# A change to a kernel

A Trainium2 kernel in Tile for eight cores. Each change is traced through the code before it is run; then its result is given, and at the end why.

## The reference

~~~python
import numpy as np
import jax
import jax.numpy as jnp
def _softmax(x, axis=-1):
    return jax.nn.softmax(x, axis=axis)
def _gelu(x):
    return jax.nn.gelu(x, approximate=True)
def _silu(x):
    return jax.nn.silu(x)
def _sigmoid(x):
    return jax.nn.sigmoid(x)
def _layernorm(x, axis=-1, eps=1e-05):
    m = jnp.mean(x, axis=axis, keepdims=True)
    v = jnp.var(x, axis=axis, keepdims=True)
    return (x - m) / jnp.sqrt(v + eps)
def _scatter_add(tgt, idx, src, axis=0):
    return tgt.at[idx].add(src)
def _segment_sum(src, seg, n):
    return jax.ops.segment_sum(src, seg, n)
kernel_name = 'mk_flamingo_gated_d1_seqx_r4_7b8cae'
def setup_float32(seed: int=0):
    np.random.seed(seed)
    _w = jnp.asarray
    def _rec_inputs():
        import jax
        import jax.numpy as jnp
        _rk = jax.random.key(0)
        x = 7.22e-05 + 1 * jax.random.normal(jax.random.fold_in(_rk, 1), (4, 512, 512), jnp.float32)
        _lenS = 512 - jax.random.randint(jax.random.fold_in(_rk, 7), (4,), 0, max(1, 512 // 4) + 1, jnp.int32)
        _lenS2 = 512 - jax.random.randint(jax.random.fold_in(_rk, 8), (4,), 0, max(1, 512 // 4) + 1, jnp.int32)
        _ctx_1024P = jax.random.normal(jax.random.fold_in(_rk, 11), (4, 16, 256), jnp.float32)
        _ctx_1024c = jax.random.dirichlet(jax.random.fold_in(_rk, 511), 0.3 * jnp.ones((16,), jnp.float32), (4, 512))
        _ctx_1024t = jnp.einsum('bsk,bkd->bsd', _ctx_1024c, _ctx_1024P)
        _ctx_1024t = _ctx_1024t * jax.lax.rsqrt(jnp.mean(jnp.square(_ctx_1024t)) + 1e-12) * 0.953939
        ctx_1024 = 2.81802e-05 + 1.00001 * (_ctx_1024t + 0.3 * jax.random.normal(jax.random.fold_in(_rk, 611), (4, 512, 256), jnp.float32))
        _g = jax.random.normal(jax.random.fold_in(_rk, 9001), (2, 1), jnp.float32)
        _g = jnp.sign(_g) * jnp.maximum(jnp.abs(_g), 1.0) + (_g == 0) * 1.0
        g_xattn = _g[0]
        g_ffn = _g[1]
        return (x, ctx_1024, g_xattn, g_ffn)
    x, ctx_1024, g_xattn, g_ffn = _rec_inputs()
    def _L0_xattn_setup():
        import jax, jax.numpy as jnp
        import numpy as np
        key = jax.random.key(0)
        ks = jax.random.split(key, 6)
        B, L, N, C, D = (8, 128, 512, 256, 128)
        return {'teacher_logits': jax.random.normal(ks[0], (B, L, N), dtype=jnp.float32), 'teacher_features': jax.random.normal(ks[1], (B, N, C), dtype=jnp.float32), 'Wq': jax.random.normal(ks[2], (D, C), dtype=jnp.float32) * (1.0 / np.sqrt(C)), 'bq': jnp.zeros((D,), dtype=jnp.float32), 'Wk': jax.random.normal(ks[3], (D, C), dtype=jnp.float32) * (1.0 / np.sqrt(C)), 'bk': jnp.zeros((D,), dtype=jnp.float32)}
    _L0_xattn_all = _L0_xattn_setup()
    _L0_xattn_in = {k: v for k, v in _L0_xattn_all.items() if k in ('Wq', 'bq', 'Wk', 'bk')}
    del _L0_xattn_all
    def _L0_ffn_setup():
        import jax, jax.numpy as jnp
        import numpy as np
        D_IN = 512
        D_OUT = 512
        EPS = 1e-05
        key = jax.random.key(0)
        k_x, k_w = jax.random.split(key)
        x = jax.random.normal(k_x, (8, 512, D_IN), dtype=jnp.float32)
        weight = jax.random.normal(k_w, (D_OUT, D_IN), dtype=jnp.float32)
        gamma = jnp.ones((D_OUT,), dtype=jnp.float32)
        beta = jnp.zeros((D_OUT,), dtype=jnp.float32)
        ln_weight = jnp.ones((D_IN,), dtype=jnp.float32)
        ln_bias = jnp.zeros((D_IN,), dtype=jnp.float32)
        return {'x': x, 'weight': weight, 'gamma': gamma, 'beta': beta, 'ln_weight': ln_weight, 'ln_bias': ln_bias}
    _L0_ffn_all = _L0_ffn_setup()
    _L0_ffn_in = {k: v for k, v in _L0_ffn_all.items() if k in ('weight', 'gamma', 'beta', 'ln_weight', 'ln_bias')}
    del _L0_ffn_all
    return {'x': x, 'ctx_1024': ctx_1024, 'g_xattn': g_xattn, 'g_ffn': g_ffn, 'L0_xattn_Wq': _L0_xattn_in['Wq'], 'L0_xattn_bq': _L0_xattn_in['bq'], 'L0_xattn_Wk': _L0_xattn_in['Wk'], 'L0_xattn_bk': _L0_xattn_in['bk'], 'L0_ffn_weight': _L0_ffn_in['weight'], 'L0_ffn_gamma': _L0_ffn_in['gamma'], 'L0_ffn_beta': _L0_ffn_in['beta'], 'L0_ffn_ln_weight': _L0_ffn_in['ln_weight'], 'L0_ffn_ln_bias': _L0_ffn_in['ln_bias']}
def reference_float32(x, ctx_1024, g_xattn, g_ffn, L0_xattn_Wq, L0_xattn_bq, L0_xattn_Wk, L0_xattn_bk, L0_ffn_weight, L0_ffn_gamma, L0_ffn_beta, L0_ffn_ln_weight, L0_ffn_ln_bias):
    import jax
    import jax.numpy as jnp
    def _L0_xattn_ref(teacher_logits, teacher_features, Wq, bq, Wk, bk):
        import jax, jax.numpy as jnp
        import numpy as np
        query = jnp.einsum('bnc,dc->bnd', teacher_features, Wq) + bq
        key = jnp.einsum('bnc,dc->bnd', teacher_features, Wk) + bk
        energy = jnp.einsum('bnd,bmd->bnm', query, key)
        attention = jax.nn.softmax(energy, axis=-1)
        x_m = jnp.einsum('bln,bmn->blm', teacher_logits, attention)
        return x_m
    def _L0_ffn_ref(x, weight, gamma, beta, ln_weight, ln_bias):
        import jax, jax.numpy as jnp
        import numpy as np
        D_IN = 512
        D_OUT = 512
        EPS = 1e-05
        mean = jnp.mean(x, axis=-1, keepdims=True)
        var = jnp.mean(jnp.square(x - mean), axis=-1, keepdims=True)
        xn = (x - mean) * jax.lax.rsqrt(var + EPS) * ln_weight + ln_bias
        quant_w = jnp.sign(weight)
        scale = jnp.max(jnp.abs(weight))
        out = jnp.einsum('bsk,ok->bso', xn, quant_w)
        return out * scale * gamma + beta
    x = x + jnp.tanh(g_xattn[0]) * _L0_xattn_ref(_layernorm(x, axis=-1), ctx_1024, L0_xattn_Wq, L0_xattn_bq, L0_xattn_Wk, L0_xattn_bk)
    x = x + jnp.tanh(g_ffn[0]) * _L0_ffn_ref(_layernorm(x, axis=-1), L0_ffn_weight, L0_ffn_gamma, L0_ffn_beta, L0_ffn_ln_weight, L0_ffn_ln_bias)
    return x
_drawn_inputs = setup_float32
def setup_float32(seed=0):
    import zlib
    import numpy as np
    out = dict(_drawn_inputs(seed))
    spreads = {'L0_xattn_bq': (0.0, 0.1),
     'L0_xattn_bk': (0.0, 0.1),
     'L0_ffn_gamma': (1.0, 0.2),
     'L0_ffn_beta': (0.0, 0.1),
     'L0_ffn_ln_weight': (1.0, 0.2),
     'L0_ffn_ln_bias': (0.0, 0.1)}
    factors = {}
    for name, (base, spread) in spreads.items():
        noise = np.random.default_rng([zlib.crc32(name.encode()), seed]).standard_normal(out[name].shape)
        drawn = base * np.exp(spread * noise) if base else spread * noise
        out[name] = jnp.asarray(drawn.astype(out[name].dtype))
    for name, factor in factors.items():
        out[name] = (out[name] * factor).astype(out[name].dtype)
    return out
def setup_inputs():
    return {k: jnp.asarray(v).astype(jnp.bfloat16) for k, v in setup_float32(0).items()}
def reference(**inputs):
    out = reference_float32(**{k: v.astype(jnp.float32) for k, v in inputs.items()})
    return jax.tree.map(lambda v: v.astype(jnp.bfloat16), out)
~~~

## The kernel

This version passes the check below.

~~~python
from contextlib import ExitStack
import concourse.bass as bass
from concourse import mybir
from concourse.kernels.custom_comms.operand import get_peer_info
from concourse.libnrt import PhysicalAddress
from concourse.replica_groups import logical_to_physical_core_id
F32 = mybir.dt.float32
BF = mybir.dt.bfloat16
ACT = mybir.ActivationFunctionType
ALU = mybir.AluOpType
AX = mybir.AxisListType
ET = mybir.EngineType
P = 128
EPS = 1e-5
def input_shard_spec():
    return {
        "x": (("core_a", "core_b"), "hbm", None),
        "ctx_1024": (("core_a", "core_b"), None, None),
        "L0_ffn_weight": (("core_b", "hbm"), None),
        "L0_ffn_gamma": (("core_b", "hbm"),),
    }
def bits(m):
    return bin(m).count("1")
def four(mask, k):
    assert mask == 0xFFFF
    return 0xF << (4 * k)
class Arm:
    def __init__(self, arm):
        self.r = arm.logical % 8
        self.h = self.r % 2
        base = arm.logical - self.r
        self.pas = [PhysicalAddress.from_phys(logical_to_physical_core_id(base + q)) for q in range(8)]
        self.pa = arm.pa
    def to(self, q):
        return get_peer_info(self.pa, self.pas[q])
    def mask(self, src, dst):
        return get_peer_info(self.pas[src], self.pas[dst]).peer_dma_mask
def kernel(tc, ins, outs):
    nc = tc.nc
    x = ins["x"][0]
    ctx = ins["ctx_1024"][0]
    out = outs[0]
    with ExitStack() as es:
        sb = es.enter_context(tc.sbuf_pool(name="sb", bufs=1))
        ps = es.enter_context(tc.psum_pool(name="ps", bufs=8))
        es.enter_context(tc.manual_schedule())
        def pst(shape=None, dt=F32):
            return ps.tile(shape or [P, 512], dt, name="pt", tag="pt")
        def t(shape, dt, name):
            return sb.tile(shape, dt, name=name)
        ctx_sb = t([P, 4, 256], BF, "ctx_sb")
        wq_sb = t([P, 256], BF, "wq_sb")
        wk_sb = t([P, 256], BF, "wk_sb")
        x_sb = t([P, 2, 512], BF, "x_sb")
        w_sb = t([P, 512], BF, "w_sb")
        bq_sb = t([P, 1], BF, "bq_sb")
        gam = t([P, 1], BF, "gam")
        lnr = t([8, P], BF, "lnr")
        crow = t([3, 512], BF, "crow")
        g2 = t([P, 2], BF, "g2")
        nc.gpsimd.dma_start(out=wk_sb[:], in_=ins["L0_xattn_Wk"][:, :])
        nc.scalar.preload_act_table(ACT.Exp)
        zero = t([P, 512], BF, "zero")
        nc.vector.memset(zero[:], 0.0)
        ident = t([P, P], BF, "ident")
        nc.gpsimd.memset(ident[:], 0.0)
        nc.gpsimd.affine_select(
            out=ident[:], in_=ident[:], compare_op=ALU.not_equal, fill=1.0, base=0,
            pattern=[[-1, P]], channel_multiplier=1,
        )
        nc.gpsimd.dma_start(out=bq_sb[:], in_=ins["L0_xattn_bq"][:].rearrange("(p o) -> p o", o=1))
        nc.gpsimd.dma_start(out=g2[:, 0:1], in_=ins["g_xattn"][:].partition_broadcast(P))
        nc.gpsimd.dma_start(out=g2[:, 1:2], in_=ins["g_ffn"][:].partition_broadcast(P))
        nc.gpsimd.dma_start(out=gam[:], in_=ins["L0_ffn_gamma"][:].rearrange("(p o) -> p o", o=1))
        for a in tc.SwitchCoreId([ET.SP], n=128):
            h = Arm(a).h
            hs = (h, 1 - h)
            def load_ctx(s):
                nc.sync.dma_start(
                    out=ctx_sb[:, 2 * s : 2 * s + 2],
                    in_=ctx[hs[s] * 256 : hs[s] * 256 + 256, :].rearrange("(j p) c -> p j c", p=P),
                )
            def load_x(i, s):
                nc.sync.dma_start(
                    out=x_sb[:, i, s * 256 : s * 256 + 256],
                    in_=x[i * P : (i + 1) * P, hs[s] * 256 : hs[s] * 256 + 256],
                )
            load_ctx(0)
            nc.sync.dma_start(out=wq_sb[:], in_=ins["L0_xattn_Wq"][:, :])
            load_ctx(1)
            load_x(0, 0)
            load_x(0, 1)
            nc.sync.dma_start(out=w_sb[:], in_=ins["L0_ffn_weight"][:, :])
            for k, nm in enumerate(("L0_ffn_ln_weight", "L0_ffn_ln_bias")):
                for s in range(2):
                    nc.sync.dma_start(
                        out=lnr[4 * k + 2 * s : 4 * k + 2 * s + 2, :],
                        in_=ins[nm][hs[s] * 256 : hs[s] * 256 + 256].rearrange("(c p) -> c p", p=P),
                    )
            load_x(1, 0)
            load_x(1, 1)
            for s in range(2):
                nc.sync.dma_start(
                    out=crow[2:3, s * 256 : s * 256 + 256],
                    in_=ins["L0_ffn_beta"][hs[s] * 256 : hs[s] * 256 + 256].rearrange("(o c) -> o c", o=1),
                )
        ones_b = t([P, P], BF, "ones_b")
        nc.vector.memset(ones_b[:], 1.0)
        mhalf = t([P, 1], F32, "mhalf")
        nc.vector.memset(mhalf[:], -0.5)
        z3 = t([1, 3], BF, "z3")
        nc.vector.memset(z3[:], 0.0)
        dm3 = t([P, 2, 3], BF, "dm3")
        nc.vector.memset(dm3[:], 0.0)
        slab = t([P, 512], BF, "slab")
        wmax = t([P, 2], BF, "wmax")
        WM = t([P, 4, 2], BF, "WM")
        WT = t([P, 4, 512], BF, "WT")
        aown = [t([P, 4, P], BF, f"aown{i}") for i in range(2)]
        aoth = [t([P, 4, P], BF, f"aoth{i}") for i in range(2)]
        mine = [t([P, 512], BF, f"mine{i}") for i in range(2)]
        gath = [[t([P, 2, 512], BF, f"gath{i}_{q}") for q in range(4)] for i in range(2)]
        shared = [WT[:], WM[:], aoth[0][:], aoth[1][:]] + [gath[i][q][:] for i in range(2) for q in range(4)]
        cc = es.enter_context(tc.collective(replica_groups=[list(range(8))], shared_outs=shared, sems=24))
        sW, sA, sO, lW, lA, lO = cc.sems[0], cc.sems[1:3], cc.sems[3:17], cc.sems[17], cc.sems[18:20], cc.sems[20:22]
        sM, lM = cc.sems[22:24]
        warm = pst()
        def keep_warm(n):
            for _ in range(n):
                nc.tensor.matmul(warm[:], lhsT=zero[:, :P], rhs=zero[:], start=True, stop=True)
        tg = t([P, 2], F32, "tg")
        xc = t([P, 2, 512], BF, "xc")
        xs = t([P, 2, 512], BF, "xs")
        xsT = [t([P, 4, P], BF, f"xsT{i}") for i in range(2)]
        st = t([P, 2, 2, 6], F32, "st")
        mv = t([P, 2, 2], F32, "mv")
        ve = t([P, 2], F32, "ve")
        rs = t([P, 2], F32, "rs")
        def x_half(i, s):
            nc.vector.bn_stats(st[:, i, s], x_sb[:, i, s * 256 : s * 256 + 256])
        def x_stats(i):
            nc.vector.bn_aggr(mv[:, i], st[:, i])
            nc.vector.tensor_scalar(
                out=ve[:, i : i + 1], in0=mv[:, i, 1:2], scalar1=EPS, scalar2=None, op0=ALU.add
            )
            nc.gpsimd.tensor_tensor(out=rs[:, i : i + 1], in0=ve[:, i : i + 1], in1=mhalf[:], op=ALU.pow)
        def x_centre(i):
            nc.vector.tensor_scalar(
                out=xc[:, i], in0=x_sb[:, i], scalar1=mv[:, i, 0:1], scalar2=None, op0=ALU.subtract
            )
        def x_scale(i):
            nc.vector.tensor_scalar(
                out=rs[:, i : i + 1], in0=rs[:, i : i + 1], scalar1=tg[:, 0:1], scalar2=None, op0=ALU.mult
            )
            nc.vector.tensor_scalar(
                out=xs[:, i], in0=x_sb[:, i], scalar1=mv[:, i, 0:1], scalar2=rs[:, i : i + 1],
                op0=ALU.subtract, op1=ALU.mult,
            )
        def x_transpose(i):
            px = pst([P, 4, P], BF)
            for c in range(4):
                nc.tensor.transpose(px[:, c, :], xs[:, i, c * P : (c + 1) * P], ident[:])
            return px
        ctxT = t([P, 2, 4, P], BF, "ctxT")
        def ctx_transposes(s):
            pc = pst([P, 2, 2, P], BF)
            for c in range(2):
                for j in range(2):
                    nc.tensor.transpose(pc[:, c, j, :], ctx_sb[:, 2 * s + j, c * P : (c + 1) * P], ident[:])
            return pc
        keep_warm(4)
        pc = ctx_transposes(0)
        nc.vector.tensor_copy(ctxT[:, :, 0:2], pc[:])
        M = t([P, 2, 256], BF, "M")
        u = t([P, 2], F32, "u")
        pM = [pst([P, 256]), pst([P, 258])]
        for c in range(2):
            nc.tensor.matmul(pM[c][:, 0:256], lhsT=wq_sb[:, c * P : (c + 1) * P], rhs=wk_sb[:], start=True, stop=True)
        for c in range(2):
            nc.tensor.matmul(
                pM[1][:, 256 + c : 257 + c], lhsT=wk_sb[:, c * P : (c + 1) * P], rhs=bq_sb[:], start=True, stop=True
            )
        nc.vector.tensor_copy(M[:, 0], pM[0][:])
        nc.scalar.copy(M[:, 1], pM[1][:, 0:256])
        nc.scalar.copy(u[:], pM[1][:, 256:258])
        pc = ctx_transposes(1)
        nc.vector.tensor_copy(ctxT[:, :, 2:4], pc[:])
        nc.scalar.activation(out=tg[:], in_=g2[:], func=ACT.Tanh)
        nc.scalar.activation(out=z3[:, 2:3], in_=g2[0:1, 1:2], func=ACT.Tanh)
        GT = t([P, 2, 256], BF, "GT")
        pG = [pst([P, 2, P]), pst([P, 2, P])]
        for k in range(2):
            for c in range(2):
                nc.tensor.matmul(
                    pG[k][:], lhsT=M[:, c, k * P : (k + 1) * P], rhs=ctxT[:, c, 0:2], start=c == 0, stop=c == 1
                )
        keep_warm(1)
        x_half(0, 0)
        x_half(0, 1)
        nc.scalar.activation(out=GT[:, 0], in_=pG[0][:].rearrange("c j p -> c (j p)"), func=ACT.Identity, bias=u[:, 0:1])
        nc.vector.tensor_scalar(
            out=GT[:, 1], in0=pG[1][:].rearrange("c j p -> c (j p)"), scalar1=u[:, 1:2], scalar2=None, op0=ALU.add
        )
        x_stats(0)
        p_sb = t([P, 2, 512], BF, "p_sb")
        nmax = t([P, 2], F32, "nmax")
        ssum = t([P, 2], F32, "ssum")
        rsum = t([P, 2], F32, "rsum")
        diag = t([P, 2, P], BF, "diag")
        pe = []
        for i in range(2):
            pe.append(pst())
            for c in range(2):
                nc.tensor.matmul(
                    pe[i][:], lhsT=GT[:, c, i * P : (i + 1) * P], rhs=ctxT[:, c], start=c == 0, stop=c == 1
                )
        def row_max(i):
            nc.vector.tensor_reduce(out=nmax[:, i : i + 1], in_=pe[i][:], axis=AX.X, op=ALU.max, negate=True)
        def row_exp(i):
            nc.scalar.activation(
                out=p_sb[:, i, :], in_=pe[i][:], func=ACT.Exp, bias=nmax[:, i : i + 1], accum_out=ssum[:, i : i + 1]
            )
        def row_diag(i):
            nc.vector.reciprocal(rsum[:, i : i + 1], ssum[:, i : i + 1])
            nc.vector.tensor_scalar(
                out=diag[:, i, :], in0=ident[:], scalar1=rsum[:, i : i + 1], scalar2=None, op0=ALU.mult
            )
        def att_transpose(i, cs, pa):
            for c in cs:
                nc.tensor.matmul(
                    pa[:, c - cs[0], :], lhsT=p_sb[:, i, c * P : (c + 1) * P], rhs=diag[:, i], start=True, stop=True
                )
        sg = t([P, 512], BF, "sg")
        gs = t([P, 1], F32, "gs")
        gdiag = t([P, P], BF, "gdiag")
        nc.scalar.activation(out=sg[:], in_=w_sb[:], func=ACT.Sign)
        nc.gpsimd.tensor_tensor(out=gs[:], in0=gam[:], in1=tg[:, 1:2], op=ALU.mult)
        nc.gpsimd.tensor_scalar(
            out=gdiag[:], in0=ident[:], scalar1=gs[:, 0:1], scalar2=1.0, op0=ALU.mult, op1=ALU.mult
        )
        def w_max(k):
            nc.vector.tensor_reduce(
                out=wmax[:, k : k + 1], in_=w_sb[:, k * 256 : k * 256 + 256], axis=AX.X, op=ALU.max,
                apply_absolute_value=True,
            )
        x_scale(0)
        row_max(0)
        row_max(1)
        px = x_transpose(0)
        pl = pst([P, 8], BF)
        nc.tensor.transpose(pl[:], lnr[:], ident[0:8, 0:8])
        pf = pst([P, 4, P])
        for c in range(4):
            nc.tensor.matmul(pf[:, c, :], lhsT=sg[:, c * P : (c + 1) * P], rhs=gdiag[:], start=True, stop=True)
        keep_warm(4)
        nc.scalar.copy(slab[:], pf[:].rearrange("k c o -> k (c o)"))
        row_exp(0)
        row_exp(1)
        lnc = t([P, 8], F32, "lnc")
        lncb = t([P, 2, 4], BF, "lncb")
        nc.vector.tensor_copy(xsT[0][:], px[:])
        nc.vector.tensor_copy(lnc[:], pl[:])
        nc.vector.tensor_copy(lncb[:].rearrange("p a c -> p (a c)"), pl[:])
        def die_send(src, dst_of, sem, local):
            for a in tc.SwitchCoreId([ET.Pool], n=128):
                m = Arm(a)
                tr = []
                for k in range(4):
                    q = m.r // 4 * 4 + k
                    i = m.to(q)
                    to = dst_of((m.r % 4 + 2 * (q % 2)) % 4)
                    dst = lambda ap: bass.Dst(ap, rid=i.peer_routing_id, pnc=i.peer_pid, write_sem=sem.sem)
                    n = src.shape[-1]
                    if q % 2 == 0 or n != 512:
                        pieces = [([src], [dst(to)])]
                    else:
                        pieces = [
                            ([src[:, 0:256]], [dst(to[:, 256:512])]),
                            ([src[:, 256:512]], [dst(to[:, 0:256])]),
                        ]
                    tr.append(bass.RemoteDMATransfer(dma_engine_mask=four(i.peer_dma_mask, k), pieces=pieces))
                cc.remote_dma_fused(tr, local_sem=local)
        die_send(slab[:], lambda j: WT[:, j], sW, lW)
        row_diag(0)
        w_max(0)
        row_diag(1)
        x_centre(0)
        w_max(1)
        def att_send(s):
            for a in tc.SwitchCoreId([ET.Pool], n=128):
                m = Arm(a)
                i = m.to(m.r ^ 1)
                cc.remote_dma(
                    aoth[s][:], aown[s][:], remote_sem=sA[s], pid=i.peer_pid, routing_id=i.peer_routing_id,
                    dma_engine_mask=i.peer_dma_mask, local_sem=lA[s],
                )
        pa = pst([P, 4, P])
        att_transpose(0, range(4), pa)
        nc.scalar.copy(aown[0][:], pa[:])
        att_send(0)
        die_send(wmax[:], lambda j: WM[:, j], sM, lM)
        keep_warm(1)
        pa = [pst([P, 2, P]), pst([P, 2, P])]
        for g in range(2):
            att_transpose(1, range(2 * g, 2 * g + 2), pa[g])
        nc.scalar.copy(aown[1][:, 0:2], pa[0][:])
        nc.vector.tensor_copy(aown[1][:, 2:4], pa[1][:])
        att_send(1)
        att = aown + aoth
        x1T = [t([P, 4, P], BF, f"x1T{i}") for i in range(2)]
        x1b = [t([P, 512], F32, f"x1b{i}") for i in range(2)]
        st2 = t([P, 2, 2, 6], F32, "st2")
        mv2 = t([P, 2, 2], F32, "mv2")
        r2 = t([P, 2], F32, "r2")
        dmr = t([3, 2, P], BF, "dmr")
        z3r = t([3, P], BF, "z3r")
        is2 = t([P, 1], F32, "is2")
        pp = [[None, None], [None, None]]
        pff = [None, None]
        def nch(c, k):
            return k if c < 2 else (k + 2) % 4
        def wchunk(c):
            return WT[:, :, c * P : (c + 1) * P]
        def x1T_chunk(i, c):
            pt = pst([P, P])
            for k in range(4):
                nc.tensor.matmul(pt[:], lhsT=att[c][:, nch(c, k)], rhs=xsT[i][:, k], start=k == 0, stop=False)
            nc.tensor.matmul(pt[:], lhsT=xc[:, i, c * P : (c + 1) * P], rhs=ident[:], start=False, stop=True)
            if c % 2 == 0:
                nc.vector.tensor_scalar(
                    out=x1T[i][:, c], in0=pt[:], scalar1=lnc[:, c : c + 1], scalar2=None, op0=ALU.mult
                )
            else:
                nc.scalar.activation(out=x1T[i][:, c], in_=pt[:], func=ACT.Copy, scale=lnc[:, c : c + 1])
        def x1_start(i, s):
            pp[i][s] = pst([P, 2, P])
            nc.tensor.matmul(
                pp[i][s][:].rearrange("l c m -> l (c m)"), lhsT=ident[:], rhs=x_sb[:, i, s * 256 : s * 256 + 256],
                start=True, stop=False,
            )
        def x1_chunk(i, c):
            s = c // 2
            for k in range(4):
                nc.tensor.matmul(
                    pp[i][s][:, c % 2], lhsT=xsT[i][:, k], rhs=att[c][:, nch(c, k)], start=False,
                    stop=c % 2 == 1 and k == 3,
                )
            if c % 2 == 1:
                nc.vector.bn_stats(st2[:, i, s], pp[i][s][:].rearrange("l c m -> l (c m)"))
        def ffn_chunk(i, c):
            if c == 0:
                pff[i] = pst([P, 4, P])
            nc.tensor.matmul(pff[i][:], lhsT=x1T[i][:, c], rhs=wchunk(c), start=c == 0, stop=False)
        def stats(i):
            nc.vector.bn_aggr(mv2[:, i], st2[:, i])
            nc.vector.tensor_scalar(
                out=r2[:, i : i + 1], in0=mv2[:, i, 1:2], scalar1=EPS * EPS / (1 + EPS), scalar2=is2[:, 0:1],
                op0=ALU.add, op1=ALU.mult,
            )
            nc.vector.tensor_tensor(out=dm3[:, i, 0:1], in0=mv[:, i, 0:1], in1=mv2[:, i, 0:1], op=ALU.subtract)
            nc.gpsimd.tensor_tensor(out=r2[:, i : i + 1], in0=r2[:, i : i + 1], in1=mhalf[:], op=ALU.pow)
        def mean_row(i):
            pd = pst([3, P])
            nc.tensor.matmul(pd[:], lhsT=dm3[:, i], rhs=ident[:], start=True, stop=True)
            nc.scalar.copy(dmr[:, i], pd[:])
        def residual(i, s):
            o = pp[i][s][:].rearrange("l c m -> l (c m)")
            cols = slice(s * 256, s * 256 + 256)
            nc.tensor.matmul(o, lhsT=z3r[:], rhs=crow[:, cols], start=False, stop=True, skip_group_check=True)
            nc.scalar.copy(x1b[i][:, cols], o)
        def finish(i):
            pf2 = pff[i][:].rearrange("l j o -> l (j o)")
            nc.tensor.matmul(pf2, lhsT=dmr[:, i], rhs=crow[:], start=False, stop=True)
            nc.vector.scalar_tensor_tensor(
                out=mine[i][:], in0=pf2, scalar=r2[:, i : i + 1], in1=x1b[i][:], op0=ALU.mult, op1=ALU.add
            )
        def send_stage(i):
            for a in tc.SwitchCoreId([ET.Pool, ET.SP], n=128):
                m = Arm(a)
                if m.r:
                    n = m.to(0)
                    dst = lambda ap: bass.Dst(
                        ap, rid=n.peer_routing_id, pnc=n.peer_pid, write_sem=sO[7 * i + m.r - 1].sem
                    )
                    g = gath[i][m.r // 2][:, m.r % 2]
                    if m.h == 0:
                        pieces = [([mine[i][:]], [dst(g)])]
                    else:
                        pieces = [
                            ([mine[i][:, 0:256]], [dst(g[:, 256:512])]),
                            ([mine[i][:, 256:512]], [dst(g[:, 0:256])]),
                        ]
                    cc.remote_dma_fused(
                        [bass.RemoteDMATransfer(dma_engine_mask=n.peer_dma_mask, pieces=pieces)], local_sem=lO[i]
                    )
                    if i:
                        for k in range(2):
                            cc.wait_inc(
                                lO[k], bits(n.peer_dma_mask), acquire_for_writing=[mine[k][:]], block_collective=True
                            )
                else:
                    ov = out.rearrange("b (h i p) m -> i p (b h) m", h=2, i=2)
                    nc.sync.dma_start(out=ov[i, :, 0], in_=mine[i][:])
                    for k in range(4):
                        for q in (2 * k, 2 * k + 1):
                            if q:
                                cc.wait_inc(
                                    sO[7 * i + q - 1], bits(m.mask(q, 0)), acquire=[gath[i][k][:, q % 2]]
                                )
                        if k:
                            nc.sync.dma_start(out=ov[i, :, 2 * k : 2 * k + 2], in_=gath[i][k][:])
                        else:
                            nc.sync.dma_start(out=ov[i, :, 1], in_=gath[i][k][:, 1])
        cc.wait_inc(sW, 16, acquire=[WT[:]])
        cc.wait_inc(sM, 16, acquire=[WM[:]])
        cc.wait_inc(sA[0], 16, acquire=[aoth[0][:]])
        cc.wait_inc(sA[1], 16, acquire=[aoth[1][:]])
        x1_start(0, 0)
        x1_start(0, 1)
        x1T_chunk(0, 0)
        x1_chunk(0, 0)
        x1T_chunk(0, 1)
        x1_chunk(0, 1)
        pcs = pst([2, 4, P])
        for c in range(4):
            nc.tensor.matmul(pcs[:], lhsT=lncb[:, :, c], rhs=wchunk(c), start=c == 0, stop=c == 3)
        x_half(1, 0)
        x_half(1, 1)
        x_stats(1)
        wm = t([P, 1], BF, "wm")
        nc.vector.tensor_reduce(out=wm[:], in_=WM[:], axis=AX.XY, op=ALU.max)
        pm = pst([1, P], BF)
        nc.tensor.transpose(pm[:], wm[:], ident[:])
        ffn_chunk(0, 0)
        nc.vector.tensor_reduce(out=z3[:, 1:2], in_=pm[:], axis=AX.X, op=ALU.max)
        nc.scalar.copy(crow[0:2, :], pcs[:].rearrange("l j o -> l (j o)"))
        x1T_chunk(0, 2)
        x1_chunk(0, 2)
        ps2 = pst([P, 1])
        nc.tensor.matmul(ps2[:], lhsT=ones_b[0:1, :], rhs=z3[:, 1:2], start=True, stop=True)
        pz = pst([3, P])
        nc.tensor.matmul(pz[:], lhsT=z3[:], rhs=ones_b[0:1, :], start=True, stop=True)
        sc = t([P, 1], F32, "sc")
        sc2 = t([P, 1], F32, "sc2")
        nc.vector.tensor_copy(sc[:], ps2[:])
        nc.vector.tensor_scalar(
            out=sc2[:], in0=sc[:], scalar1=sc[:, 0:1], scalar2=1.0 / (1 + EPS), op0=ALU.mult, op1=ALU.mult
        )
        nc.vector.reciprocal(is2[:], sc2[:])
        nc.scalar.copy(z3r[:], pz[:])
        ffn_chunk(0, 1)
        x1_chunk(0, 3)
        x1T_chunk(0, 3)
        stats(0)
        x_scale(1)
        ffn_chunk(0, 2)
        residual(0, 0)
        residual(0, 1)
        ffn_chunk(0, 3)
        mean_row(0)
        px = x_transpose(1)
        finish(0)
        send_stage(0)
        nc.vector.tensor_copy(xsT[1][:], px[:])
        x_centre(1)
        x1_start(1, 0)
        x1_start(1, 1)
        for c in range(4):
            x1_chunk(1, c)
        stats(1)
        for c in range(4):
            x1T_chunk(1, c)
        residual(1, 0)
        residual(1, 1)
        for c in range(4):
            ffn_chunk(1, c)
        mean_row(1)
        finish(1)
        cc.wait_inc(lW, 16, acquire_for_writing=[slab[:]], block_collective=True)
        cc.wait_inc(lM, 16, acquire_for_writing=[wmax[:]], block_collective=True)
        for k in range(2):
            cc.wait_inc(lA[k], 16, acquire_for_writing=[aown[k][:]], block_collective=True)
        send_stage(1)
~~~

## The check

Each version is built for the chip and then run in the instruction-level simulator with its race detector on. The run must end, and the outputs must be finite and agree with the reference within bounds. A version can fail by a data race, a semaphore race, a deadlock, NaN or inf, wrong values, a read of memory that it has not written, or a refusal by the build. The simulator fills memory that was never written with NaN and refuses most reads of bytes that still belong to an earlier tile. Tile gives a tile its slot at its first write; tiles of one tag take their slots in the order in which the code first writes them, while other ready work may be reordered; a deadlock over slots is found when the kernel is built.

## Change 1, to the kernel above

~~~diff
--- before.py
+++ after.py
@@ -11,6 +11,7 @@
 AX = mybir.AxisListType
 ET = mybir.EngineType
 P = 128
+SLAB = 514
 EPS = 1e-5
 def input_shard_spec():
     return {
@@ -58,20 +59,21 @@
         lnr = t([8, P], BF, "lnr")
         crow = t([3, 512], BF, "crow")
         g2 = t([P, 2], BF, "g2")
-        nc.gpsimd.dma_start(out=wk_sb[:], in_=ins["L0_xattn_Wk"][:, :])
+        lnw = t([P, 512], BF, "lnw")
         nc.scalar.preload_act_table(ACT.Exp)
         zero = t([P, 512], BF, "zero")
         nc.vector.memset(zero[:], 0.0)
         ident = t([P, P], BF, "ident")
         nc.gpsimd.memset(ident[:], 0.0)
+        nc.gpsimd.dma_start(out=wk_sb[:], in_=ins["L0_xattn_Wk"][:, :])
+        nc.gpsimd.dma_start(out=bq_sb[:], in_=ins["L0_xattn_bq"][:].rearrange("(p o) -> p o", o=1))
         nc.gpsimd.affine_select(
             out=ident[:], in_=ident[:], compare_op=ALU.not_equal, fill=1.0, base=0,
             pattern=[[-1, P]], channel_multiplier=1,
         )
-        nc.gpsimd.dma_start(out=bq_sb[:], in_=ins["L0_xattn_bq"][:].rearrange("(p o) -> p o", o=1))
-        nc.gpsimd.dma_start(out=g2[:, 0:1], in_=ins["g_xattn"][:].partition_broadcast(P))
         nc.gpsimd.dma_start(out=g2[:, 1:2], in_=ins["g_ffn"][:].partition_broadcast(P))
         nc.gpsimd.dma_start(out=gam[:], in_=ins["L0_ffn_gamma"][:].rearrange("(p o) -> p o", o=1))
+        nc.gpsimd.dma_start(out=g2[:, 0:1], in_=ins["g_xattn"][:].partition_broadcast(P))
         for a in tc.SwitchCoreId([ET.SP], n=128):
             h = Arm(a).h
             hs = (h, 1 - h)
@@ -92,17 +94,18 @@
             load_x(0, 1)
             nc.sync.dma_start(out=w_sb[:], in_=ins["L0_ffn_weight"][:, :])
             for k, nm in enumerate(("L0_ffn_ln_weight", "L0_ffn_ln_bias")):
-                for s in range(2):
-                    nc.sync.dma_start(
-                        out=lnr[4 * k + 2 * s : 4 * k + 2 * s + 2, :],
-                        in_=ins[nm][hs[s] * 256 : hs[s] * 256 + 256].rearrange("(c p) -> c p", p=P),
-                    )
+                nc.sync.dma_start(out=lnr[4 * k : 4 * k + 4, :], in_=ins[nm][:].rearrange("(c p) -> c p", p=P))
             load_x(1, 0)
             load_x(1, 1)
             for s in range(2):
                 nc.sync.dma_start(
                     out=crow[2:3, s * 256 : s * 256 + 256],
                     in_=ins["L0_ffn_beta"][hs[s] * 256 : hs[s] * 256 + 256].rearrange("(o c) -> o c", o=1),
+                )
+            for s in range(2):
+                nc.sync.dma_start(
+                    out=lnw[:, s * 256 : s * 256 + 256],
+                    in_=ins["L0_ffn_ln_weight"][hs[s] * 256 : hs[s] * 256 + 256].partition_broadcast(P),
                 )
         ones_b = t([P, P], BF, "ones_b")
         nc.vector.memset(ones_b[:], 1.0)
@@ -112,18 +115,17 @@
         nc.vector.memset(z3[:], 0.0)
         dm3 = t([P, 2, 3], BF, "dm3")
         nc.vector.memset(dm3[:], 0.0)
-        slab = t([P, 512], BF, "slab")
-        wmax = t([P, 2], BF, "wmax")
-        WM = t([P, 4, 2], BF, "WM")
-        WT = t([P, 4, 512], BF, "WT")
+        slab = t([P, SLAB], BF, "slab")
+        csum = t([2, P], BF, "csum")
+        csr = t([2, 512], BF, "csr")
+        WT = t([P, 4, SLAB], BF, "WT")
         aown = [t([P, 4, P], BF, f"aown{i}") for i in range(2)]
         aoth = [t([P, 4, P], BF, f"aoth{i}") for i in range(2)]
         mine = [t([P, 512], BF, f"mine{i}") for i in range(2)]
         gath = [[t([P, 2, 512], BF, f"gath{i}_{q}") for q in range(4)] for i in range(2)]
-        shared = [WT[:], WM[:], aoth[0][:], aoth[1][:]] + [gath[i][q][:] for i in range(2) for q in range(4)]
-        cc = es.enter_context(tc.collective(replica_groups=[list(range(8))], shared_outs=shared, sems=24))
+        shared = [WT[:], csr[:], aoth[0][:], aoth[1][:]] + [gath[i][q][:] for i in range(2) for q in range(4)]
+        cc = es.enter_context(tc.collective(replica_groups=[list(range(8))], shared_outs=shared, sems=22))
         sW, sA, sO, lW, lA, lO = cc.sems[0], cc.sems[1:3], cc.sems[3:17], cc.sems[17], cc.sems[18:20], cc.sems[20:22]
-        sM, lM = cc.sems[22:24]
         warm = pst()
         def keep_warm(n):
             for _ in range(n):
@@ -140,14 +142,12 @@
             nc.vector.bn_stats(st[:, i, s], x_sb[:, i, s * 256 : s * 256 + 256])
         def x_stats(i):
             nc.vector.bn_aggr(mv[:, i], st[:, i])
+            x_rstd(i)
+        def x_rstd(i):
             nc.vector.tensor_scalar(
                 out=ve[:, i : i + 1], in0=mv[:, i, 1:2], scalar1=EPS, scalar2=None, op0=ALU.add
             )
             nc.gpsimd.tensor_tensor(out=rs[:, i : i + 1], in0=ve[:, i : i + 1], in1=mhalf[:], op=ALU.pow)
-        def x_centre(i):
-            nc.vector.tensor_scalar(
-                out=xc[:, i], in0=x_sb[:, i], scalar1=mv[:, i, 0:1], scalar2=None, op0=ALU.subtract
-            )
         def x_scale(i):
             nc.vector.tensor_scalar(
                 out=rs[:, i : i + 1], in0=rs[:, i : i + 1], scalar1=tg[:, 0:1], scalar2=None, op0=ALU.mult
@@ -173,20 +173,18 @@
         nc.vector.tensor_copy(ctxT[:, :, 0:2], pc[:])
         M = t([P, 2, 256], BF, "M")
         u = t([P, 2], F32, "u")
-        pM = [pst([P, 256]), pst([P, 258])]
+        pM = [pst([P, 256]), pst([P, 256])]
         for c in range(2):
-            nc.tensor.matmul(pM[c][:, 0:256], lhsT=wq_sb[:, c * P : (c + 1) * P], rhs=wk_sb[:], start=True, stop=True)
-        for c in range(2):
-            nc.tensor.matmul(
-                pM[1][:, 256 + c : 257 + c], lhsT=wk_sb[:, c * P : (c + 1) * P], rhs=bq_sb[:], start=True, stop=True
-            )
-        nc.vector.tensor_copy(M[:, 0], pM[0][:])
-        nc.scalar.copy(M[:, 1], pM[1][:, 0:256])
-        nc.scalar.copy(u[:], pM[1][:, 256:258])
+            nc.tensor.matmul(pM[c][:], lhsT=wq_sb[:, c * P : (c + 1) * P], rhs=wk_sb[:], start=True, stop=True)
+        nc.scalar.copy(M[:, 0], pM[0][:])
+        nc.vector.tensor_copy(M[:, 1], pM[1][:])
         pc = ctx_transposes(1)
         nc.vector.tensor_copy(ctxT[:, :, 2:4], pc[:])
-        nc.scalar.activation(out=tg[:], in_=g2[:], func=ACT.Tanh)
-        nc.scalar.activation(out=z3[:, 2:3], in_=g2[0:1, 1:2], func=ACT.Tanh)
+        pu = pst([P, 2])
+        for c in range(2):
+            nc.tensor.matmul(pu[:, c : c + 1], lhsT=wk_sb[:, c * P : (c + 1) * P], rhs=bq_sb[:], start=True, stop=True)
+        nc.scalar.copy(u[:], pu[:])
+        nc.scalar.activation(out=tg[:, 1:2], in_=g2[:, 1:2], func=ACT.Tanh)
         GT = t([P, 2, 256], BF, "GT")
         pG = [pst([P, 2, P]), pst([P, 2, P])]
         for k in range(2):
@@ -201,19 +199,14 @@
         nc.vector.tensor_scalar(
             out=GT[:, 1], in0=pG[1][:].rearrange("c j p -> c (j p)"), scalar1=u[:, 1:2], scalar2=None, op0=ALU.add
         )
-        x_stats(0)
         p_sb = t([P, 2, 512], BF, "p_sb")
         nmax = t([P, 2], F32, "nmax")
         ssum = t([P, 2], F32, "ssum")
         rsum = t([P, 2], F32, "rsum")
         diag = t([P, 2, P], BF, "diag")
-        pe = []
-        for i in range(2):
-            pe.append(pst())
-            for c in range(2):
-                nc.tensor.matmul(
-                    pe[i][:], lhsT=GT[:, c, i * P : (i + 1) * P], rhs=ctxT[:, c], start=c == 0, stop=c == 1
-                )
+        pe = [pst(), pst()]
+        def energies(i, c):
+            nc.tensor.matmul(pe[i][:], lhsT=GT[:, c, i * P : (i + 1) * P], rhs=ctxT[:, c], start=c == 0, stop=c == 1)
         def row_max(i):
             nc.vector.tensor_reduce(out=nmax[:, i : i + 1], in_=pe[i][:], axis=AX.X, op=ALU.max, negate=True)
         def row_exp(i):
@@ -238,75 +231,63 @@
         nc.gpsimd.tensor_scalar(
             out=gdiag[:], in0=ident[:], scalar1=gs[:, 0:1], scalar2=1.0, op0=ALU.mult, op1=ALU.mult
         )
+        x_stats(0)
         def w_max(k):
             nc.vector.tensor_reduce(
-                out=wmax[:, k : k + 1], in_=w_sb[:, k * 256 : k * 256 + 256], axis=AX.X, op=ALU.max,
+                out=slab[:, 512 + k : 513 + k], in_=w_sb[:, k * 256 : k * 256 + 256], axis=AX.X, op=ALU.max,
                 apply_absolute_value=True,
             )
-        x_scale(0)
-        row_max(0)
-        row_max(1)
-        px = x_transpose(0)
-        pl = pst([P, 8], BF)
-        nc.tensor.transpose(pl[:], lnr[:], ident[0:8, 0:8])
+        energies(0, 0)
+        energies(0, 1)
         pf = pst([P, 4, P])
         for c in range(4):
             nc.tensor.matmul(pf[:, c, :], lhsT=sg[:, c * P : (c + 1) * P], rhs=gdiag[:], start=True, stop=True)
-        keep_warm(4)
-        nc.scalar.copy(slab[:], pf[:].rearrange("k c o -> k (c o)"))
+        energies(1, 0)
+        energies(1, 1)
+        pl = pst([P, 8], BF)
+        nc.tensor.transpose(pl[:], lnr[:], ident[0:8, 0:8])
+        nc.scalar.copy(slab[:, 0:512], pf[:].rearrange("k c o -> k (c o)"))
+        nc.scalar.activation(out=tg[:, 0:1], in_=g2[:, 0:1], func=ACT.Tanh)
+        nc.scalar.activation(out=z3[:, 2:3], in_=g2[0:1, 1:2], func=ACT.Tanh)
+        keep_warm(2)
+        w_max(0)
+        row_max(0)
+        row_max(1)
         row_exp(0)
         row_exp(1)
-        lnc = t([P, 8], F32, "lnc")
         lncb = t([P, 2, 4], BF, "lncb")
-        nc.vector.tensor_copy(xsT[0][:], px[:])
-        nc.vector.tensor_copy(lnc[:], pl[:])
         nc.vector.tensor_copy(lncb[:].rearrange("p a c -> p (a c)"), pl[:])
-        def die_send(src, dst_of, sem, local):
-            for a in tc.SwitchCoreId([ET.Pool], n=128):
-                m = Arm(a)
-                tr = []
-                for k in range(4):
-                    q = m.r // 4 * 4 + k
-                    i = m.to(q)
-                    to = dst_of((m.r % 4 + 2 * (q % 2)) % 4)
-                    dst = lambda ap: bass.Dst(ap, rid=i.peer_routing_id, pnc=i.peer_pid, write_sem=sem.sem)
-                    n = src.shape[-1]
-                    if q % 2 == 0 or n != 512:
-                        pieces = [([src], [dst(to)])]
-                    else:
-                        pieces = [
-                            ([src[:, 0:256]], [dst(to[:, 256:512])]),
-                            ([src[:, 256:512]], [dst(to[:, 0:256])]),
-                        ]
-                    tr.append(bass.RemoteDMATransfer(dma_engine_mask=four(i.peer_dma_mask, k), pieces=pieces))
-                cc.remote_dma_fused(tr, local_sem=local)
-        die_send(slab[:], lambda j: WT[:, j], sW, lW)
+        w_max(1)
+        pcs = pst([2, P])
+        for c in range(4):
+            nc.tensor.matmul(
+                pcs[:], lhsT=lncb[:, :, c], rhs=slab[:, c * P : (c + 1) * P], start=c == 0, stop=c == 3
+            )
+        keep_warm(2)
         row_diag(0)
-        w_max(0)
+        nc.vector.tensor_copy(csum[:], pcs[:])
+        x_scale(0)
+        for a in tc.SwitchCoreId([ET.Pool], n=128):
+            m = Arm(a)
+            tr = []
+            for k in range(4):
+                q = m.r // 4 * 4 + k
+                i = m.to(q)
+                jj = (m.r % 4 + 2 * (q % 2)) % 4
+                dst = lambda ap: bass.Dst(ap, rid=i.peer_routing_id, pnc=i.peer_pid, write_sem=sW.sem)
+                if q % 2 == 0:
+                    pieces = [([slab[:]], [dst(WT[:, jj])])]
+                else:
+                    pieces = [
+                        ([slab[:, 0:256]], [dst(WT[:, jj, 256:512])]),
+                        ([slab[:, 256:512]], [dst(WT[:, jj, 0:256])]),
+                        ([slab[:, 512:SLAB]], [dst(WT[:, jj, 512:SLAB])]),
+                    ]
+                pieces.append(([csum[:]], [dst(csr[:, jj * P : (jj + 1) * P])]))
+                tr.append(bass.RemoteDMATransfer(dma_engine_mask=four(i.peer_dma_mask, k), pieces=pieces))
+            cc.remote_dma_fused(tr, local_sem=lW)
         row_diag(1)
-        x_centre(0)
-        w_max(1)
-        def att_send(s):
-            for a in tc.SwitchCoreId([ET.Pool], n=128):
-                m = Arm(a)
-                i = m.to(m.r ^ 1)
-                cc.remote_dma(
-                    aoth[s][:], aown[s][:], remote_sem=sA[s], pid=i.peer_pid, routing_id=i.peer_routing_id,
-                    dma_engine_mask=i.peer_dma_mask, local_sem=lA[s],
-                )
-        pa = pst([P, 4, P])
-        att_transpose(0, range(4), pa)
-        nc.scalar.copy(aown[0][:], pa[:])
-        att_send(0)
-        die_send(wmax[:], lambda j: WM[:, j], sM, lM)
-        keep_warm(1)
-        pa = [pst([P, 2, P]), pst([P, 2, P])]
-        for g in range(2):
-            att_transpose(1, range(2 * g, 2 * g + 2), pa[g])
-        nc.scalar.copy(aown[1][:, 0:2], pa[0][:])
-        nc.vector.tensor_copy(aown[1][:, 2:4], pa[1][:])
-        att_send(1)
-        att = aown + aoth
+        x1c = [t([P, 512], BF, f"x1c{i}") for i in range(2)]
         x1T = [t([P, 4, P], BF, f"x1T{i}") for i in range(2)]
         x1b = [t([P, 512], F32, f"x1b{i}") for i in range(2)]
         st2 = t([P, 2, 2, 6], F32, "st2")
@@ -321,22 +302,12 @@
             return k if c < 2 else (k + 2) % 4
         def wchunk(c):
             return WT[:, :, c * P : (c + 1) * P]
-        def x1T_chunk(i, c):
-            pt = pst([P, P])
-            for k in range(4):
-                nc.tensor.matmul(pt[:], lhsT=att[c][:, nch(c, k)], rhs=xsT[i][:, k], start=k == 0, stop=False)
-            nc.tensor.matmul(pt[:], lhsT=xc[:, i, c * P : (c + 1) * P], rhs=ident[:], start=False, stop=True)
-            if c % 2 == 0:
-                nc.vector.tensor_scalar(
-                    out=x1T[i][:, c], in0=pt[:], scalar1=lnc[:, c : c + 1], scalar2=None, op0=ALU.mult
-                )
-            else:
-                nc.scalar.activation(out=x1T[i][:, c], in_=pt[:], func=ACT.Copy, scale=lnc[:, c : c + 1])
+        def flat(ap):
+            return ap.rearrange("l c m -> l (c m)")
         def x1_start(i, s):
             pp[i][s] = pst([P, 2, P])
             nc.tensor.matmul(
-                pp[i][s][:].rearrange("l c m -> l (c m)"), lhsT=ident[:], rhs=x_sb[:, i, s * 256 : s * 256 + 256],
-                start=True, stop=False,
+                flat(pp[i][s][:]), lhsT=ident[:], rhs=x_sb[:, i, s * 256 : s * 256 + 256], start=True, stop=False
             )
         def x1_chunk(i, c):
             s = c // 2
@@ -345,8 +316,42 @@
                     pp[i][s][:, c % 2], lhsT=xsT[i][:, k], rhs=att[c][:, nch(c, k)], start=False,
                     stop=c % 2 == 1 and k == 3,
                 )
-            if c % 2 == 1:
-                nc.vector.bn_stats(st2[:, i, s], pp[i][s][:].rearrange("l c m -> l (c m)"))
+        def x1_centre(i, s):
+            cols = slice(s * 256, s * 256 + 256)
+            nc.vector.scalar_tensor_tensor(
+                out=x1c[i][:, cols], in0=flat(pp[i][s][:]), scalar=mv[:, i, 0:1], in1=lnw[:, cols],
+                op0=ALU.subtract, op1=ALU.mult,
+            )
+        def x1_stats(i, s):
+            nc.vector.bn_stats(st2[:, i, s], flat(pp[i][s][:]))
+        def x1_transpose(i, s):
+            pt = pst([P, 2, P], BF)
+            for c in range(2):
+                m = s * 256 + c * P
+                nc.tensor.transpose(pt[:, c], x1c[i][:, m : m + P], ident[:])
+            nc.scalar.copy(x1T[i][:, 2 * s : 2 * s + 2], pt[:])
+        def att_send(s):
+            for a in tc.SwitchCoreId([ET.Pool], n=128):
+                m = Arm(a)
+                i = m.to(m.r ^ 1)
+                cc.remote_dma(
+                    aoth[s][:], aown[s][:], remote_sem=sA[s], pid=i.peer_pid, routing_id=i.peer_routing_id,
+                    dma_engine_mask=i.peer_dma_mask, local_sem=lA[s],
+                )
+        pa = pst([P, 4, P])
+        att_transpose(0, range(4), pa)
+        px = x_transpose(0)
+        nc.vector.tensor_copy(xsT[0][:], px[:])
+        nc.scalar.copy(aown[0][:], pa[:])
+        att_send(0)
+        x1_start(0, 0)
+        pa = [pst([P, 2, P]), pst([P, 2, P])]
+        for g in range(2):
+            att_transpose(1, range(2 * g, 2 * g + 2), pa[g])
+        nc.scalar.copy(aown[1][:, 0:2], pa[0][:])
+        nc.vector.tensor_copy(aown[1][:, 2:4], pa[1][:])
+        att_send(1)
+        att = aown + aoth
         def ffn_chunk(i, c):
             if c == 0:
                 pff[i] = pst([P, 4, P])
@@ -411,73 +416,73 @@
                             nc.sync.dma_start(out=ov[i, :, 2 * k : 2 * k + 2], in_=gath[i][k][:])
                         else:
                             nc.sync.dma_start(out=ov[i, :, 1], in_=gath[i][k][:, 1])
-        cc.wait_inc(sW, 16, acquire=[WT[:]])
-        cc.wait_inc(sM, 16, acquire=[WM[:]])
+        cc.wait_inc(sW, 16, acquire=[WT[:], csr[:]])
         cc.wait_inc(sA[0], 16, acquire=[aoth[0][:]])
         cc.wait_inc(sA[1], 16, acquire=[aoth[1][:]])
-        x1_start(0, 0)
-        x1_start(0, 1)
-        x1T_chunk(0, 0)
-        x1_chunk(0, 0)
-        x1T_chunk(0, 1)
-        x1_chunk(0, 1)
-        pcs = pst([2, 4, P])
-        for c in range(4):
-            nc.tensor.matmul(pcs[:], lhsT=lncb[:, :, c], rhs=wchunk(c), start=c == 0, stop=c == 3)
         x_half(1, 0)
         x_half(1, 1)
-        x_stats(1)
+        x1_chunk(0, 0)
+        x1_chunk(0, 1)
         wm = t([P, 1], BF, "wm")
-        nc.vector.tensor_reduce(out=wm[:], in_=WM[:], axis=AX.XY, op=ALU.max)
+        nc.vector.tensor_reduce(out=wm[:], in_=WT[:, :, 512:SLAB], axis=AX.XY, op=ALU.max)
+        x1_start(0, 1)
         pm = pst([1, P], BF)
         nc.tensor.transpose(pm[:], wm[:], ident[:])
-        ffn_chunk(0, 0)
+        x1_chunk(0, 2)
+        x1_centre(0, 0)
+        nc.vector.bn_aggr(mv[:, 1], st[:, 1])
         nc.vector.tensor_reduce(out=z3[:, 1:2], in_=pm[:], axis=AX.X, op=ALU.max)
-        nc.scalar.copy(crow[0:2, :], pcs[:].rearrange("l j o -> l (j o)"))
-        x1T_chunk(0, 2)
-        x1_chunk(0, 2)
+        x_rstd(1)
+        x1_stats(0, 0)
+        x1_chunk(0, 3)
+        x1_transpose(0, 0)
         ps2 = pst([P, 1])
         nc.tensor.matmul(ps2[:], lhsT=ones_b[0:1, :], rhs=z3[:, 1:2], start=True, stop=True)
         pz = pst([3, P])
         nc.tensor.matmul(pz[:], lhsT=z3[:], rhs=ones_b[0:1, :], start=True, stop=True)
+        x1_centre(0, 1)
         sc = t([P, 1], F32, "sc")
         sc2 = t([P, 1], F32, "sc2")
         nc.vector.tensor_copy(sc[:], ps2[:])
+        x1_stats(0, 1)
         nc.vector.tensor_scalar(
             out=sc2[:], in0=sc[:], scalar1=sc[:, 0:1], scalar2=1.0 / (1 + EPS), op0=ALU.mult, op1=ALU.mult
         )
+        nc.scalar.copy(z3r[:], pz[:])
+        ffn_chunk(0, 0)
+        ffn_chunk(0, 1)
+        x1_transpose(0, 1)
         nc.vector.reciprocal(is2[:], sc2[:])
-        nc.scalar.copy(z3r[:], pz[:])
-        ffn_chunk(0, 1)
-        x1_chunk(0, 3)
-        x1T_chunk(0, 3)
         stats(0)
+        nc.vector.tensor_copy(crow[0:2, :], csr[:])
         x_scale(1)
-        ffn_chunk(0, 2)
         residual(0, 0)
         residual(0, 1)
+        ffn_chunk(0, 2)
         ffn_chunk(0, 3)
         mean_row(0)
         px = x_transpose(1)
+        nc.scalar.copy(xsT[1][:], px[:])
         finish(0)
         send_stage(0)
-        nc.vector.tensor_copy(xsT[1][:], px[:])
-        x_centre(1)
-        x1_start(1, 0)
-        x1_start(1, 1)
-        for c in range(4):
-            x1_chunk(1, c)
+        for s in range(2):
+            x1_start(1, s)
+            x1_chunk(1, 2 * s)
+            x1_chunk(1, 2 * s + 1)
+            x1_centre(1, s)
+            x1_stats(1, s)
+        x1_transpose(1, 0)
+        ffn_chunk(1, 0)
+        ffn_chunk(1, 1)
+        x1_transpose(1, 1)
         stats(1)
-        for c in range(4):
-            x1T_chunk(1, c)
         residual(1, 0)
         residual(1, 1)
-        for c in range(4):
-            ffn_chunk(1, c)
+        ffn_chunk(1, 2)
+        ffn_chunk(1, 3)
         mean_row(1)
         finish(1)
-        cc.wait_inc(lW, 16, acquire_for_writing=[slab[:]], block_collective=True)
-        cc.wait_inc(lM, 16, acquire_for_writing=[wmax[:]], block_collective=True)
+        cc.wait_inc(lW, 16, acquire_for_writing=[slab[:], csum[:]], block_collective=True)
         for k in range(2):
             cc.wait_inc(lA[k], 16, acquire_for_writing=[aown[k][:]], block_collective=True)
         send_stage(1)
~~~

### Trace

1. The diff, hunk by hunk.
   - `SLAB = 514` is new.
   - `lnw` [128,512] is added. The Pool DMAs are reordered, with g2 column 0 last.
   - `lnr` is loaded in natural order by two DMAs, and `lnw` by two in `hs` order.
   - `slab` is [128,514], `WT` is [128,4,514], and `csum` [2,128] and `csr` [2,512] are new. `wmax`, `WM`, `sM` and `lM` go, leaving 22 semaphores.
   - `x_rstd` is split out and `x_centre` goes.
   - `u` comes from its own PSUM tile `pu`, and tanh is split per column.
   - `energies`, `pf`, `pl` and `w_max` are reordered. `pcs` [2,128] is now computed locally from `slab`.
   - One fused send carries slab, maxima and `csum`.
   - `x1T` now comes from `x1_centre` plus `x1_transpose`.
   - The tail is reordered, `crow[0:2]` is copied from `csr`, and the lW wait covers `csum`.

2. Early DMAs. Is the identity still correct with DMAs between `memset(ident)` and `affine_select`? The DMAs write `wk_sb` and `bq_sb` only. `gs` needs `gam` and `tg[:,1:2]`; that half of `tg` comes from `g2[:,1:2]`, whose DMA is issued earlier. `tg[:,0:1]` is written by the later Tanh, before `x_scale(0)` in the text. `z3[:,2:3]` is written before `pz`. Every reader has a writer ahead of it.

3. `lnr` order. Does natural order match `slab`? `pf[:, c, :]` takes `sg[:, c*P:(c+1)*P]`, natural chunk c, so slab chunk c holds contraction rows 128c to 128c+127. Row c of `lnr` is ln_weight chunk c and row 4+c the bias. After the transpose and the view, `lncb[:, 0, c]` and `lncb[:, 1, c]` pair with `slab[:, c*P:(c+1)*P]`. For c=0,1,3 the chunks agree, on even and odd cores. The old hs order was needed because `WT` at an odd core has swapped halves; the new sum never touches `WT`.

4. The slab send. For sender r=1, receiver q=2: jj=(1+0)%4=1. Receiver q=3: jj=(1+2)%4=3. At even receivers slots 0..3 are senders 0..3; at odd ones they are senders 2,3,0,1. `csr[:, jj*P:(jj+1)*P]` uses the same jj, so the columns of `crow[0:2]` match the j order of `wchunk` and `pff`. Odd receivers get slab 0:256 in 256:512, 256:512 in 0:256, and 512:514 unchanged. Those pieces cover all 514 columns; even receivers get the slab whole.

5. Are the sources complete at the send? `slab[:,0:512]` is written by ScalarE, columns 512 and 513 by `w_max(0)` and `w_max(1)`, and `csum` by a VectorE copy of `pcs`. All precede the fused send in the text. At reuse, `lW` 16 covers both `slab` and `csum`.

6. Semaphores. Each transfer uses `four(mask,k)`, 4 engines. Four senders give 16 on `sW`, and four transfers give 16 on `lW`. The old odd transfer already had two pieces with 16 waited, so the count goes per engine and transfer, not per piece. The new piece `csum` has only 2 partitions for 4 engines; how the helper divides it is not printed. The highest indices in `cc.sems` are 20 and 21, inside 22. No user of `sM` or `lM` remains.

7. Arrival. `cc.wait_inc(sW, 16, acquire=[WT[:], csr[:]])` precedes the `wm` reduction, `wchunk` reads and `crow[0:2]` copy. `csr` is in `shared` and has no local writer, so no local write can race with the remote ones. Closed.

8. The new algebra. Old: x1T = (x1 − mean_x) transposed, times ln_weight per partition. New: `x1c` = (pp − mv)·lnw by column, then transposed. `pp[i][s]` columns are in hs order, since `x_sb` is loaded that way, and `lnw` uses the same `hs[s]`. `x1T[:, 2s:2s+2]` then faces `wchunk` 2s and 2s+1, also in hs order. The correction `mv − mv2` times `crow` row 0 stays right. `crow` row 1 times the max and row 2 times tanh stay as set by z3r.

9. Operand legality. `x1_centre` has one PSUM input, `lnw` in SBUF and an fp32 [P,1] scalar. The Trainium skill's PSUM page allows VectorE at most one PSUM tensor input, so this fits. `pt` is a BF transpose output and is read, not written, by ScalarE. The `csum` and `crow[0:2]` copies start at partition 0 on both sides. Pool gets no PSUM operand.

10. Is `pp` read at the right state? For s=0: `x1_start(0,0)` clears the bank and writes 256 columns; chunks 0 and 1 add, with stop at c=1,k=3; then come centre and stats, and `residual(0,0)` later. For s=1: start, chunk 2, chunk 3, centre, stats, residual. Item 1 runs the same per s. Chunks 2 and 3 read `aoth`, acquired on sA before. The other groups opened meanwhile (the two `pa` tiles, `pm`, `pt`, `ps2`, `pz`, `pff`) have their own tiles, so no `first_mm` clear reaches `pp`.

11. PSUM slots, 8 under tag "pt". First writes: warm, pc, pM0, pM1, pc, pu, pG0, pG1, pe0, pf, pe1, pl, pcs, pa, px, pp00, pa0, pa1, pp01, pm, pt, ps2, pz, pff0, pt, pd, px. Around `pl`: warm, pe0, pf, pe1, pl, which is 5. `warm` ends before the send. Around `pff0`: pp00, pp01, ps2, pz, pff0, with `pm` and the first `pt` at most, which is 7. In item 1: pp10, pp11, pt, pff1, pt, pd, which is 6. Each slot freed has its last reader earlier in the text, so no cycle forms. The list `pe = [pst(), pst()]` takes slots only at `energies(0,0)` and `energies(1,0)`, with `pf` between.

12. Tail values. `is2` is written before `stats(0)` reads it; `z3r` and `crow[0:2]` before `residual`; `dmr` before `finish`. `bn_aggr(mv[:,1])` follows both `x_half(1, ·)`, and `x_rstd(1)` precedes `x_scale(1)`. `xs[:,1]`, then `px`, then `xsT[1]` come before `x1_chunk(1,0)`. `xc` is left unwritten and unread, and reads no NaN.

13. Could a wait order engines into a ring between cores? Each core issues the slab send and both attention sends before any `wait_inc` on `sW` or `sA`. Those sends wait for no arrivals on `sW` or `sA`, so on these counts no core waits on a peer that waits on it.

14. Weighing. No race, unwritten read or misplaced index was found. The riskiest new access is the remote write of `csum` into `csr` beside the slab; `acquire=[WT[:], csr[:]]` on 16 closes it, with the residual doubt of two partitions over four engines inside an unseen helper. The forecast is that the version passes.

Verdict before the run: it passes the check (chance of passing: 82 in 100).

### Result

The version passed the check.

## Why change 1 passed

A near version gave wrong values:

~~~text
AssertionError: relative error 8.247376e-02 > 2e-2
assert 0.08247376058830803 < 0.02
~~~

From that version to this one (the hunks that bear on the fault; 13 others are left out):

~~~diff
--- before.py
+++ after.py
@@ -95,9 +95,5 @@
             nc.sync.dma_start(out=w_sb[:], in_=ins["L0_ffn_weight"][:, :])
             for k, nm in enumerate(("L0_ffn_ln_weight", "L0_ffn_ln_bias")):
-                for s in range(2):
-                    nc.sync.dma_start(
-                        out=lnr[4 * k + 2 * s : 4 * k + 2 * s + 2, :],
-                        in_=ins[nm][hs[s] * 256 : hs[s] * 256 + 256].rearrange("(c p) -> c p", p=P),
-                    )
+                nc.sync.dma_start(out=lnr[4 * k : 4 * k + 4, :], in_=ins[nm][:].rearrange("(c p) -> c p", p=P))
             load_x(1, 0)
             load_x(1, 1)
~~~

The easiest break is the order of the rows of `lnr`. The change moves the column sums from `wchunk(c)`, in each core's half order, to `slab[:, c * P : (c + 1) * P]`, filled from `sg` in natural order on every core.

`nc.sync.dma_start(out=lnr[4 * k : 4 * k + 4, :], ...)` puts weight and bias in natural order too. So `lncb[:, :, c]` meets the same 128 contraction rows for c = 0 to 3.

The near version loaded `lnr` by `hs[s] * 256`. Its `pcs` lines are not printed; since no hunk that bears on the fault touches them, they are read here as the same sum over `slab`. On even cores `hs` is (0, 1), which is harmless. On odd cores it is (1, 0): chunk 0 of `slab` met weight and bias 256:384, and chunk 2 met 0:128. The wrong `csum` of each odd core went to all four cores of the die, into `crow[0:2]`. Row 0 scales the mean correction and row 1 carries the bias term, which gives finite wrong numbers: relative error 8.247376e-02 against 2e-2.

The message names no lines. The `lnr` load is the value-changing difference that the code shows, and it was not run alone. The rule, equal contraction order in both operands, comes from the code. In the kernel before the change the `hs` order was right, because `WT` on odd cores had swapped halves.

On a chip. No chip run of this version is shown, and a pass in the simulator leaves that open.

The trace in hindsight. The forecast was right. Step 3 decided it: it paired natural `slab` chunks with natural `lnr` rows and said why the `hs` order had been needed before. It lists c=0,1,3 only; c=2 agrees as well. Steps 4 and 8 matched the `csr` columns and the `lnw` halves. Step 6 left open how two partitions of `csum` divide over four engines, since the helper is not printed. The pass settles that doubt for the simulator only. Step 11's claim that no cycle over slots forms also holds, since the build succeeded.

To carry over. When a contraction moves from a received buffer with a core-dependent order to a local one, check on an odd core that the other operand's load uses the local buffer's order.
